# A change to a kernel

A Trainium2 kernel in raw Bass. Each change is traced through the code before it is run; then its result is given, and at the end why.

## The inputs

From the reference program:

~~~python
kernel_name = 'mk_conv_preact_d2_conv_nchw128_r4_5c31e9'
~~~

The reference program's inputs, by name, type and shape:

~~~text
x: float32 [4, 32, 64, 64]
L0_conv_conv_a_w: float32 [16, 32, 3, 3]
L0_conv_conv_a_b: float32 [16]
L0_conv_conv_b_w: float32 [16, 32, 3, 3]
L0_conv_conv_b_b: float32 [16]
L0_conv_bn_a_gamma: float32 [16]
L0_conv_bn_a_beta: float32 [16]
L0_conv_bn_a_mean: float32 [16]
L0_conv_bn_a_var: float32 [16]
L0_conv_bn_b_gamma: float32 [16]
L0_conv_bn_b_beta: float32 [16]
L0_conv_bn_b_mean: float32 [16]
L0_conv_bn_b_var: float32 [16]
L0_conv_att_a_w: float32 [1, 18, 1, 1]
L0_conv_att_a_b: float32 [1]
L0_conv_att_b_w: float32 [1, 18, 1, 1]
L0_conv_att_b_b: float32 [1]
L0_conv_att_bn_a_gamma: float32 [1]
L0_conv_att_bn_a_beta: float32 [1]
L0_conv_att_bn_a_mean: float32 [1]
L0_conv_att_bn_a_var: float32 [1]
L0_conv_att_bn_b_gamma: float32 [1]
L0_conv_att_bn_b_beta: float32 [1]
L0_conv_att_bn_b_mean: float32 [1]
L0_conv_att_bn_b_var: float32 [1]
L0_conv_attn_a_w: float32 [1, 4, 3, 3]
L0_conv_attn_b_w: float32 [1, 4, 3, 3]
L0_conv_scale1: float32 []
L0_conv_scale2: float32 []
L1_conv_offset_w: float32 [18, 32, 3, 3]
L1_conv_offset_b: float32 [18]
L1_conv_mod_w: float32 [9, 32, 3, 3]
L1_conv_mod_b: float32 [9]
L1_conv_weight: float32 [32, 32, 3, 3]
L1_conv_bias: float32 [32]
L1_conv_gamma: float32 [32]
L1_conv_beta: float32 [32]
~~~

## The kernel

This version passes the check below. Parts that the changes do not touch are left out, as marked.

~~~python
import concourse.bass as bass
from concourse import mybir
from contextlib import ExitStack
import itertools
import numpy as np
B, C, H, W = 4, 32, 64, 64
NPIX = H * W
KK = 9
BR = C // 2
P128 = B * C
PAD_T = 2
XR, XC = H + 6, W + 2
AR = H + 2
CH_ROWS = 8
NCH = H // CH_ROWS
HH = H // 2
NQ = HH // CH_ROWS
NT = B * HH
NOFF = 27
NCOL = B * NOFF
ATT_ROWS = KK * B * 2
POS_ROWS = KK * 4
MAP_ROWS = ATT_ROWS + POS_ROWS
IMLEN = H * AR
NATT = B * 2
NPOS = 4
GRP_ROWS = 3 * C
NPART = 3
NXP = NPART * B
SELK = NXP * 2 + 2
KW = KK * C
G3 = 3 * C
GW = KK * G3
ZPIECE = 10
ZLEAD = 6
ZSLOTS = HH + ZLEAD
KEPT = 14
X_ENDS = (0, 2, 4, 6, 7, 8)
BR_EPS, ATT_EPS, GN_EPS, BN_EPS = 1e-3, 1e-5, 1e-5, 1e-5
BANK = 512
CREDIT = 4
V_CB, V_GAMMA, V_BETA, V_MEAN, V_VAR, V_ATTW, V_SCALE, V_DBIAS, V_DGAMMA, V_DBETA = range(10)
A_WGH, A_WGW, A_B, A_GAMMA, A_BETA, A_MEAN, A_VAR = range(7)
def conv_deform_kernel(nc, d, scratch, out):
    f32 = mybir.dt.float32
    bf16 = mybir.dt.bfloat16
    ALU = mybir.AluOpType
    ACT = mybir.ActivationFunctionType
    AX = mybir.AxisListType
    ds = bass.ds
    ctx = ExitStack()
    with ctx:
        def sb(name, shape, dt=f32):
            return ctx.enter_context(nc.sbuf_tensor(name, shape, dt))
        def sem(name):
            return ctx.enter_context(nc.semaphore(name))
# ... lines 57 to 70 left out
        identh = sb("identh", [P128, P128], bf16)
# ... lines 72 to 96 left out
        def xrep_of(flat):
            return flat[0:3 * C, :].rearrange("p (b n) -> p b n", b=B)
        REP = B * CH_ROWS * XC
# ... lines 100 to 104 left out
            prod[:, :, :].rearrange("p a n -> p (a n)")[:, 0:REP],
            offs[:, :, :].rearrange("p y n -> p (y n)")[:, 0:REP],
            hy[:, :, :].rearrange("p n r -> p (n r)")[:, 0:REP],
            areg[:, 0:REP], areg[:, REP:2 * REP],
            free_p[:, 0:REP], free_p[:, REP:2 * REP])]
        xrep2 = [xrep_of(v) for v in (xrep_homes[i] for i in (0, 1, 2, 0, 1, 2, 1, 2))]
        REUSES = (None, None, None, 0, 1, 2, 4, 5)
        blkm = wreg[0:GRP_ROWS, KK * P128:(KK + 2) * P128].rearrange("p (s m) -> p s m", s=2)
        mapw = wreg[0:GRP_ROWS, (KK + 2) * P128:(KK + 5) * P128].rearrange("p (x m) -> p x m", x=3)
        tpart = wreg[:, :].bitcast(bf16)
        far_x = wreg[:, 0:6 * P128].rearrange("p (i k m) -> p i k m", i=2, k=3)
        far_z = wreg[:, 6 * P128:6 * P128 + 2 * KW].rearrange("p (i k o) -> p k i o", i=2, k=KK)
        far_p = wreg[:, 6 * P128 + 2 * KW:6 * P128 + 4 * KW].rearrange("p (k i o) -> p k i o", k=KK, i=2)
# ... lines 118 to 122 left out
        attrep = zflat[0:GRP_ROWS, 0:AR * AR].rearrange("p (r x) -> p r x", x=AR)
# ... lines 124 to 132 left out
        sel_far = far_tab[0:SELK, B * KW:].bitcast(bf16).rearrange("p (e n) -> p e n", n=P128)
        out_t = zflat[:, 0:NPIX]
        f_sb = preg[:, 0:2 * NPIX].bitcast(f32)
        px = preg[0:SELK, :].rearrange("p (k n) -> p k n", k=KK)
        acc = areg[:, 0:NPIX].rearrange("p (y b o) -> p y b o", y=HH, b=B)
        parts = areg[:, REP:REP + HH * NPART * B * KK // 2].bitcast(bf16)\
            .rearrange("p (y k q b) -> p y k q b", y=HH, k=KK, q=NPART)
        sig = dist[:, 0:2, 0:BANK]
        bstats = dist[:, 0, 0:NCH * 6].rearrange("p (c s) -> p c s", s=6)
        hyt = prod[:, :, :].rearrange("p a n -> p (a n)")[:, 0:HH * B * KK]
        ps = ctx.enter_context(nc.psum_tensor("ps", [P128, 8 * BANK], f32))
        x_loaded = [sem(f"x_loaded{i}") for i in range(len(X_ENDS) - 1)]
        xrep_ready = [sem(f"xrep_ready{c}") for c in range(NCH)]
# ... lines 146 to 164 left out
        attpad_zeroed = sem("attpad_zeroed")
# ... lines 166 to 173 left out
        pos_loaded = sem("pos_loaded")
# ... lines 175 to 189 left out
        off_ready = sem("off_ready")
# ... lines 191 to 193 left out
        tp_saved = sem("tp_saved")
        px_ready = sem("px_ready")
# ... lines 196 to 202 left out
        xparts_ready = sem("xparts_ready")
        xparts_stored = sem("xparts_stored")
# ... lines 205 to 239 left out
        def per_tile(ap):
            return ap.rearrange("p (y b k) -> p y b k", y=HH, b=B)
        HALF = W // 2
        ZH = KW // 2
        def dist_ps(bank):
            return ps[:, bank * BANK:(bank + 2) * BANK].rearrange("p (h n) -> p h n", h=2)[:, :, 0:KK * HALF]
        def zt_ps(bank):
            return ps[:, bank * BANK:(bank + 2) * BANK].rearrange("p (h n) -> p h n", h=2)\
                [:, :, KK * HALF:KK * HALF + ZH]
        PAIR_BANKS = (0, 2)
        TAPS = (range(0, BANK // G3), range(BANK // G3, KK))
        def g_ps(u, h):
            at = (4 + 2 * u + h) * BANK
            return ps[:, at:at + len(TAPS[h]) * G3].rearrange("p (k r o) -> p k r o", r=3, o=C)
# ... lines 254 to 256 left out
        def z_ps(u, bank=6):
            return ps[:, (bank + u) * BANK:(bank + u) * BANK + KW]
        LEAD_BANKS = (0, 0, 2, 2, 0, 0)
        def pair(row):
            return xpad[:, ds(row, 2, step=HH), :]
        def col(i, n=P128):
            return small[0:n, i:i + 1]
        MV, RSTD, BS, BB, MV2, RSTD2, MVB, SQ, MEANB, DB, SC, SH, T0, T1 = \
            0, 2, 3, 4, 5, 7, 8, 10, 11, 12, 14, 15, 16, 17
        ROOT_IN, ROOT_OUT, ROOT_TMP = 40, 44, 48
        PX_DMAS = KK
        NLATE = 3 + B + 4
        NREP = C * 3
        REPLEN = CH_ROWS * XC
        LOADS = [(q * CH_ROWS + (ZLEAD if q else 0), (q + 1) * CH_ROWS + ZLEAD) for q in range(NQ)]
        PIECES = [(q * ZPIECE, min((q + 1) * ZPIECE, ZSLOTS)) for q in range(NQ)]
        NORM1 = NCH // 2 + 1
        block = ctx.enter_context(nc.Block())
        SYNC_ROWS, ACT_ROWS, POOL_ROWS = range(0, 4), range(4, 8), range(8, 12)
        SYNC_ROWS2, ACT_ROWS2, POOL_ROWS2 = range(0, 5), range(5, 7), range(7, 12)
        def replicate(eng, c, rows, homes, done):
            for n in rows:
                b, dy = n // 3, n % 3
                r = c * CH_ROWS + PAD_T - 1 + dy
                eng.dma_start(homes[c][dy * C:(dy + 1) * C, b, :],
                              xpad[b * C:(b + 1) * C, r:r + CH_ROWS, :].rearrange("c r x -> c (r x)"))\
                    .then_inc(done[c], 16)
        def replicate2(eng, c, rows, done=rep2_ready):
            eng.wait_ge(norm2, c + 1)
            if REUSES[c] is not None:
                eng.wait_ge(cv_ready, REUSES[c] + 1)
            replicate(eng, c, rows, xrep2, done)
        FAR = H + 2
        FAR1 = 128
        def far_rows(eng, tile, turn):
            tiles, turns, code = (eng.alloc_register(n) for n in ("far_tiles", "far_turn", "far_code"))
            eng.reg_mov(tiles, 0)
            eng.reg_mov(turns, 0)
            eng.reg_load(code, next_far[0:1, 0:1])
            with eng.While(lambda: eng.snap(code, min_val=0, max_val=NT * FAR1) < NT * FAR1):
                now = eng.snap(code, min_val=0, max_val=NT * FAR1 - 1)
                t = eng.snap(now // FAR1, min_val=0, max_val=NT - 1)
                reach_t = eng.snap(now % FAR1, min_val=1, max_val=FAR)
                y, b = eng.snap(t // B, min_val=0, max_val=HH - 1), eng.snap(t % B, min_val=0, max_val=B - 1)
                tile(b, y, eng.snap(tiles, min_val=0, max_val=NT))
                eng.reg_add(tiles, tiles, 1)
                with eng.Fori(1, reach_t + 1) as e:
                    turn(b, y, e + 1, eng.snap(turns, min_val=0, max_val=NT * FAR))
                    eng.reg_add(turns, turns, 1)
                eng.reg_load(code, next_far[0:1, ds(t + 1, 1)])
        @block.sync
        def _(sync):
            for i, (c0, c1) in enumerate(zip(X_ENDS[:-1], X_ENDS[1:])):
                sync.dma_start(x_sb[:, c0 * BANK:c1 * BANK], d["x"][:, c0 * BANK:c1 * BANK])\
                    .then_inc(x_loaded[i], 16)
            for dy in range(3):
                sync.dma_start(w0[dy * C:(dy + 1) * C, :, :], d["w0"][:, 3 * dy:3 * dy + 3, :])\
                    .then_inc(w0_loaded, 16)
            for i in range(4):
                sync.dma_start(wz_rep[i * C:(i + 1) * C, :], d["wz"]).then_inc(wz_loaded, 16)
            sync.wait_ge(tables_zeroed, 4)
            for dy in range(3):
                for at, n, t0 in ((0, NATT, 0), (NATT, NPOS, ATT_ROWS)):
                    rows = slice(dy * C + at, dy * C + at + n)
                    sync.dma_start(rowm[rows, :], d["rowm"][t0:t0 + n, :]).then_inc(map_loaded, 16)
                    sync.dma_start(blkm[rows, :, :], d["blkm"][t0:t0 + n, :, :]).then_inc(map_loaded, 16)
            for c in range(NCH):
                sync.wait_ge(norm1, (c + 1) // 2 + 1)
# ... lines 325 to 333 left out
            sync.dma_start(identf[:, :], d["identf"]).then_inc(late_loaded, 16)
            sync.dma_start(identh[:, :], d["identh"].bitcast(bf16)).then_inc(late_loaded, 16)
            sync.dma_start(sel[:, :, :], d["sel"].bitcast(bf16)).then_inc(late_loaded, 16)
            sync.wait_ge(sig_used, NCH + CREDIT)
            sync.dma_start(px[SELK - 2:SELK, :, :], d["prow"].bitcast(bf16)).then_inc(px_ready, 16)
            def store_parts(q):
                sync.wait_ge(xparts_ready, q + 1)
                sync.wait_ge(xparts_low, q + 1)
                for b in range(B):
                    sync.dma_start(scratch.rearrange("(b q c) f -> b c q f", b=B, q=NPART)
                                   [b, :, :, PIECES[q][0] * P128:PIECES[q][1] * P128],
                                   xparts[b * C:(b + 1) * C, :, PIECES[q][0] * P128:PIECES[q][1] * P128])\
                        .then_inc(xparts_stored, 16)
            def load_piece(b, q):
                f0, f1 = LOADS[q][0] * P128, LOADS[q][1] * P128
                rows = scratch.rearrange("(b r) f -> b r f", b=B)[ds(b, 1), :, f0:f1]\
                    .rearrange("b r f -> (b r) f")
                sync.dma_start(xs_sb[0:NPART * C, f0:f1], rows).then_inc(xs_loaded, 16)
                sync.dma_start(xs_sb[NPART * C:P128, f0:f1], rows[0:C, :]).then_inc(xs_loaded, 16)
            def regroup_offsets(q0, q1, counted, taps=range(KK)):
                n = 2 * CH_ROWS * W
                g, at = q0 // 2, q0 % 2 * n
                sync.wait_ge(px_ready, 16 * (1 + counted))
                sync.wait_ge(tp_saved, q1 + CREDIT)
                for k in taps:
                    sync.dma_start(px[g * NXP:(g + 1) * NXP, k, at:at + (q1 - q0) * n],
                                   tpart[k * NXP:(k + 1) * NXP, q0 * n:q1 * n]).then_inc(px_ready, 16)
            def rows_for(*chunks):
                for c in chunks:
                    replicate2(sync, c, SYNC_ROWS2)
            rows_for(0, 1, 2, 3)
            store_parts(0)
            rows_for(4, 5)
            store_parts(1)
            rows_for(6, 7)
            regroup_offsets(0, 2, 0)
            store_parts(2)
            sync.wait_ge(off_ready, NCH)
            sync.wait_ge(xparts_stored, 16 * B * (NQ - 1))
            load_piece(0, 0)
            regroup_offsets(2, 3, PX_DMAS)
            store_parts(NQ - 1)
            regroup_offsets(3, 4, 2 * PX_DMAS)
            for q in range(1, NQ):
                sync.wait_ge(xs_loaded, 32 * q)
                if q == NQ - 1:
                    sync.wait_ge(xparts_stored, 16 * B * NQ)
                load_piece(0, q)
            with sync.Fori(1, B) as b:
                for q in range(NQ):
                    sync.wait_ge(zrow_made, b * HH + ((q + 1) * CH_ROWS - HH + 2))
                    sync.sem_inc(load_turns, 1)
                    sync.wait_ge(xs_loaded, b * (32 * NQ) + 32 * q)
                    sync.sem_inc(load_turns, 1)
                    load_piece(b, q)
            sync.wait_ge(far_zeroed, 2)
            for b in range(B):
# ... lines 391 to 400 left out
        @block.gpsimd
        def _(pool):
            pool.memset(xpad[:, :, :], 0.0).then_inc(xpad_zeroed, 1)
            pool.memset(attrep, 0.0).then_inc(attpad_zeroed, 1)
            pool.memset(woff[:, :, :], 0.0).then_inc(zeroed, 1)
            pool.memset(offbc[:, :], 0.0).then_inc(zeroed, 1)
            pool.wait_ge(attpad_zeroed, 1)
            for dy in range(3):
                at = dy * C + NATT
                pool.dma_start(attrep[at:at + NPOS, 1:1 + H, :].rearrange("p r x -> p (r x)"),
                               d["pos"][3 * dy * NPOS:(3 * dy + 1) * NPOS, :]).then_inc(pos_loaded, 16)
            for c in range(NCH):
                pool.wait_ge(norm1, (c + 1) // 2 + 1)
                replicate(pool, c, POOL_ROWS, xrep, xrep_last)
            def split_low_rows(q):
                n = PIECES[q][1] - PIECES[q][0]
                at = PIECES[q][0]
                src = xpad[:, at + HH:at + HH + n, 1:1 + W]
                rest = xrest[:, 0:n * P128].rearrange("p (n g x) -> p g n x", g=2, x=W)[:, 1]
                dst = [xparts[:, i, at * P128:(at + n) * P128]
                       .rearrange("p (n g x) -> p g n x", g=2, x=W)[:, 1] for i in range(NPART)]
                pool.tensor_copy(dst[0], src).then_inc(split_low, 1)
                pool.wait_ge(split_low, 3 * q + 1)
                if q:
                    pool.wait_ge(xparts_low, q)
                pool.tensor_tensor(rest, src, dst[0], ALU.subtract).then_inc(split_low, 1)
                pool.wait_ge(split_low, 3 * q + 2)
                pool.tensor_copy(dst[1], rest).then_inc(split_low, 1)
                pool.wait_ge(split_low, 3 * q + 3)
                pool.tensor_tensor(dst[2], rest, dst[1], ALU.subtract).then_inc(xparts_low, 1)
# ... lines 431 to 443 left out
            def far_stage(b, y, row, n):
                pool.wait_ge(far_zmade, n + CREDIT)
                pool.sem_inc(pool_turns, 1)
                for i in range(2):
# ... lines 448 to 458 left out
            for i in range(NT // 2):
                pool.wait_ge(g_used, 2 * i + 2 + CREDIT)
                for g in range(2):
                    slots = prod[:, i % 2 * 2 + g, :].rearrange("p (a n) -> p a n", a=C // 2)
# ... lines 463 to 468 left out
            pool.wait_ge(reach_ready, 2)
            pool.wait_ge(px_ready, 16 * (1 + 3 * PX_DMAS))
            far_rows(pool, lambda b, y, n: None, far_stage)
        @block.tensor
        def _(pe):
            pe.wait_ge(w0_loaded, 16 * 3)
            def conv_chunk(c, u):
                pe.wait_ge(xrep_ready[c], 16 * (len(SYNC_ROWS) + len(ACT_ROWS)))
                pe.wait_ge(xrep_last[c], 16 * len(POOL_ROWS))
                rows = xrep[c].rearrange("p b (r x) -> p b r x", x=XC)
                for dx in range(3):
                    for b in range(B):
                        mm = pe.matmul(ps[b * C:(b + 1) * C, u * BANK:(u + 1) * BANK], w0[:, dx, :],
                                       rows[:, b, :, dx:dx + W], start=dx == 0, stop=dx == 2,
                                       tile_position=(0, b * C))
                mm.then_inc(conv_ready, 1)
            def att_chunk(c, u):
                pe.wait_ge(f_ready, c + (1 + CREDIT))
                pe.wait_ge(att_saved, 2 * c + (CREDIT - 2))
                if c >= 2:
                    pe.wait_ge(att_shifted, c - 1)
                pe.matmul(ps[0:GRP_ROWS, (2 + u) * BANK:(3 + u) * BANK], attw[:, :],
                          f_sb[:, ds(c * BANK, BANK)], start=True, stop=True).then_inc(att_ready, 1)
            def map_chunk(c, u):
                last = min(c + 2, NCH)
                pe.wait_ge(att_saved, 2 * last + CREDIT)
                pe.wait_ge(att_shifted, last)
                pe.wait_ge(sig_ready, c + (CREDIT - 1))
                for dx in range(3):
                    mm = pe.matmul(ps[:, (4 + u) * BANK:(5 + u) * BANK], mapw[:, dx, :],
                                   attrep[:, c * CH_ROWS + 1:(c + 1) * CH_ROWS + 1, dx:dx + W],
                                   start=dx == 0, stop=dx == 2)
                mm.then_inc(map_ready, 1)
            conv_chunk(0, 0)
            pe.wait_ge(attw_ready, 1)
            for c in range(NCH - 1):
                pe.wait_ge(f_ready, c + CREDIT)
                conv_chunk(c + 1, (c + 1) % 2)
                att_chunk(c, c % 2)
                if c == 2:
                    pe.wait_ge(mapw_ready, 1)
                    pe.wait_ge(pos_loaded, 16 * 3)
                if c >= 2:
                    map_chunk(c - 2, c % 2)
# ... lines 513 to 515 left out
            def keep_clock(n):
                for _ in range(n):
                    pe.matmul(ps[:, 7 * BANK:8 * BANK], mapw[:, 0, :],
                              wreg[0:GRP_ROWS, KK * P128:KK * P128 + BANK], start=True, stop=True)
            pe.wait_ge(late_loaded, 16 * NLATE)
            def distance(b, y, bank=0):
                w = sel[:, ds(b, 1), :].rearrange("p a n -> p (a n)")
                for h in range(2):
                    mm = pe.matmul(dist_ps(bank)[:, h, :], w, px[:, :, ds(y * W + h * HALF, HALF)],
                                   start=True, stop=True)
                mm.then_inc(dist_made, 1)
            def conv2_chunk(c):
                pe.wait_ge(rep2_ready[c], 16 * (len(SYNC_ROWS2) + len(ACT_ROWS2)))
                pe.wait_ge(rep2_last[c], 16 * len(POOL_ROWS2))
                if c >= 2:
                    pe.wait_ge(cv_saved, c - 1)
                rows = xrep2[c].rearrange("p b (r x) -> p b r x", x=XC)
                for dx in range(3):
                    for b in range(B):
                        mm = pe.matmul(ps[b * C:(b + 1) * C, c % 2 * BANK:(c % 2 + 1) * BANK], woff[:, dx, :],
                                       rows[:, b, :, dx:dx + W], start=dx == 0, stop=dx == 2,
                                       tile_position=(0, b * C))
                mm.then_inc(cv_ready, 1)
            def turn_chunk(c):
                pe.wait_ge(cv_saved, c + 1)
                if c >= 2:
                    pe.wait_ge(off_saved, c - 1)
                for i in range(4):
                    mm = pe.transpose(ps[:, (2 + c % 2) * BANK + i * P128:(2 + c % 2) * BANK + (i + 1) * P128],
                                      offc[:, c % 2, i * P128:(i + 1) * P128], identf[:, :])
                mm.then_inc(off_ready, 1)
            def parts_quarter(q):
                pe.wait_ge(parts_ready, q + 1)
                pe.wait_ge(tp_saved, q + CREDIT)
                for i in range(CH_ROWS):
                    mm = pe.transpose(tp_ps[:, i * P128:(i + 1) * P128],
                                      parts[:, ds(q * CH_ROWS + i, 1), :, :, :]
                                      .rearrange("p y k q b -> p (y k q b)"), identh[:, :])
                mm.then_inc(tp_ready, 1)
            keep_clock(4)
            pe.wait_ge(st_ready, 2 * NCH - 1)
            keep_clock(4)
            for c in range(NCH):
                conv2_chunk(c)
# ... lines 560 to 565 left out
            def keep_clock_short(n):
                for _ in range(n):
                    pe.matmul(ps[:, 5 * BANK:6 * BANK], identh[0:SELK, :], tpart[0:SELK, 0:BANK],
                              start=True, stop=True)
            keep_clock_short(2)
            pe.wait_ge(reach_in, NQ)
            pe.transpose(ps[:, 6 * BANK:6 * BANK + P128], reach[:, :], identf[:, :]).then_inc(reach_t, 1)
            keep_clock_short(5)
            parts_quarter(NQ - 1)
            pe.wait_ge(reach_col, 1)
            pe.matmul(ps[0:1, 7 * BANK:7 * BANK + P128], reach_c[:, 1:2], identf[:, :],
                      start=True, stop=True).then_inc(reach_row, 1)
            pe.wait_ge(px_ready, 16 * (1 + 2 * PX_DMAS))
            pe.wait_ge(off_saved, NCH)
            distance(0, 0, PAIR_BANKS[0])
            pe.wait_ge(reach_read, 1)
            distance(0, 1, PAIR_BANKS[1])
            def z_row(n, u, bank=6):
                for i in range(2):
                    mm = pe.matmul(z_ps(u, bank), xs_sb[:, ds(n * P128, P128)], wzp[:, i, :],
                                   start=i == 0, stop=i == 1)
                return mm
# ... lines 588 to 590 left out
                def tap(g, k):
                    s = slice(g * W, (g + 1) * W)
                    return pe.matmul(out(k)[s], w[s, k, :], z(k)[s], start=True, stop=True,
                                     tile_position=(g * W, g * W))
# ... lines 595 to 603 left out
            for b in range(B):
                pe.wait_ge(xs_loaded, b * (32 * NQ) + 32)
                pe.wait_ge(zrow_saved, b * HH + CREDIT)
                pe.wait_ge(dist_ready, b * HH + 3)
                for j in range(ZLEAD):
# ... lines 609 to 611 left out
                for y in range(0, HH, 2):
                    t = b * HH + y
                    if y % CH_ROWS == 0:
                        q = y // CH_ROWS
                        pe.wait_ge(xs_loaded, (b * NQ + q + 1) * 32)
                        if t == CH_ROWS:
                            pe.wait_ge(px_ready, 16 * (1 + 3 * PX_DMAS))
                    pe.wait_ge(dist_ready, t + 3)
                    pe.wait_ge(zrow_saved, t + CREDIT)
                    if y == 0:
                        pe.wait_ge(lead_saved, (b + 1) * ZLEAD)
# ... lines 623 to 632 left out
                    def tap(u, g, k):
                        s, h = slice(g * W, (g + 1) * W), k // len(TAPS[0])
                        return pe.matmul(g_ps(g, h)[u * W:(u + 1) * W, k - TAPS[h][0], :, :], hx[s, (t + u) % 4, k, :],
                                         z_sb[s, y + u + k // 3:y + u + k // 3 + 3, k * C:(k + 1) * C],
                                         start=True, stop=True, tile_position=(g * W, u * W))
# ... lines 638 to 650 left out
            def far_tile(b, y, n):
                pe.wait_ge(dist_ready, n + (NT + 3))
                pe.wait_ge(far_loaded, 16 * (B + 2))
                half = pe.snap(y // (HH // 2), min_val=0, max_val=1)
                first = pe.snap((y % (HH // 2)) * 2, min_val=0, max_val=HH - 2)
                for i in range(2):
                    for h in range(2):
                        w = sel_far[:, ds(b * 4 + half * 2 + h, 1), :].rearrange("p a n -> p (a n)")
                        mm = pe.matmul(dist_ps(0)[:, i, :], w, px[:, :, ds(first * W + (h * W + i * HALF), HALF)],
                                       start=h == 0, stop=h == 1)
                mm.then_inc(dist_made, 1)
            def far_turn(b, y, row, n):
# ... lines 663 to 669 left out
                pe.wait_ge(far_zsaved, n + 1)
                pe.wait_ge(far_used, n + CREDIT)
                pe.sem_inc(pe_turns, 1)
                def out(k):
                    h = k // len(TAPS[0])
                    return far_ps[h][:, k - TAPS[h][0], :, :]
                sample(out, hx[:, 0], lambda k: far_z[:, k, :, :]).then_inc(far_made, 1)
            pe.wait_ge(acc_ready, NT)
            pe.wait_ge(zrow_saved, NT + CREDIT)
            pe.wait_ge(px_ready, 16 * (1 + 3 * PX_DMAS))
            far_rows(pe, far_tile, far_turn)
            pe.wait_ge(acc_final, 1)
# ... lines 682 to 696 left out
        def _(act):
# ... lines 698 to 702 left out
            for dy in range(3):
                act.dma_start(attm[:, dy * C:dy * C + NATT], d["attm"]).then_inc(params_loaded, 16)
            act.dma_start(tile_code[:, :], d["tcode"]).then_inc(map_loaded, 16)
            for dy in range(3):
# ... lines 707 to 711 left out
            def root(i, n=P128, w=1):
                act.wait_ge(root_in, i + 1)
                act.activation(small[0:n, ROOT_OUT:ROOT_OUT + w], small[0:n, ROOT_IN:ROOT_IN + w],
                               ACT.Sqrt).then_inc(root_done, 1)
# ... lines 716 to 723 left out
            def save_branches(c, u):
                act.wait_ge(conv_ready, c + 1)
                act.activation(f_sb[:, ds(c * BANK, BANK)], ps[:, u * BANK:(u + 1) * BANK],
                               ACT.Identity, bias=col(BB), scale=col(BS)).then_inc(f_ready, 1)
            def sigmoid_map(c, u):
                act.wait_ge(map_ready, c + 1)
                act.wait_ge(sig_used, c + (CREDIT - 1))
                act.activation(sig[:, u, :], ps[:, (4 + u) * BANK:(5 + u) * BANK], ACT.Sigmoid)\
                    .then_inc(sig_ready, 1)
            def shift_att(c, u):
                act.wait_ge(att_ready, c + 1)
                act.activation(attrep[2 * C:2 * C + NATT, c * CH_ROWS:(c + 1) * CH_ROWS, 1:1 + W],
                               ps[2 * C:2 * C + NATT, (2 + u) * BANK:(3 + u) * BANK]
                               .rearrange("p (r x) -> p r x", x=W), ACT.Copy).then_inc(att_shifted, 1)
            act.wait_ge(attpad_zeroed, 1)
            for c in range(NCH):
                if c < NCH // 2:
# ... lines 741 to 754 left out
            def distance(t, bank=0):
                act.activation(hx[:, t % 4, :, :].rearrange("p k (h x) -> p h k x", h=2),
                               dist_ps(bank).rearrange("p h (k x) -> p h k x", k=KK), ACT.Abs)\
                    .then_inc(dist_ready, 1)
            def weights(t):
                act.activation(dist[:, t % 4, :], dist[:, t % 4, :],
                               ACT.Relu, bias=rbias[:, 0:1], scale=-1.0).then_inc(hx_ready, 1)
            def offsets(q):
                rows = ds(q * CH_ROWS, CH_ROWS)
                act.wait_ge(off_saved, 2 * q + 2)
                act.activation(mod_v[:, rows], mod_v[:, rows], ACT.Sigmoid).then_inc(mod_ready, 1)
                for r in range(3):
                    act.activation(per_tile(hy[:, :, r])[:, rows], oy_v[:, rows], ACT.Abs,
                                   bias=rbias[:, r:r + 1]).then_inc(hya_ready, 1)
            def save_parts(q):
                rows = ds(q * CH_ROWS, CH_ROWS)
                act.wait_ge(tp_ready, q + 1)
                act.activation(tpart[0:NPART * B * KK, q * CH_ROWS * P128:(q + 1) * CH_ROWS * P128], tp_ps,
                               ACT.Copy).then_inc(tp_saved, 1)
            def save_conv2(c):
                act.wait_ge(cv_ready, c + 1)
                if c >= 2:
                    act.wait_ge(off_ready, c - 1)
                act.activation(offc[:, c % 2, :], ps[:, c % 2 * BANK:(c % 2 + 1) * BANK],
                               ACT.Identity, bias=offbc[:, :]).then_inc(cv_saved, 1)
            def save_offsets(c):
                act.wait_ge(off_ready, c + 1)
                act.activation(offs[:, 4 * c:4 * c + 4, :].rearrange("p t (b n) -> p t b n", b=B),
                               ps[:, (2 + c % 2) * BANK:(3 + c % 2) * BANK]
                               .rearrange("p (t b r) -> p t b r", t=4, b=B)[:, :, :, 0:NOFF],
                               ACT.Copy).then_inc(off_saved, 1)
# ... lines 786 to 788 left out
            for c in range(NCH):
# ... lines 790 to 792 left out
                if c >= 1:
                    save_offsets(c - 1)
                if c >= 2 and c % 2 == 0:
                    offsets(c // 2 - 1)
                if c in (5, 7):
                    save_parts((c - 5) // 2)
            save_offsets(NCH - 1)
            offsets(NQ - 1)
            save_parts(NQ - 2)
            save_parts(NQ - 1)
            for u in range(2):
                act.wait_ge(dist_made, u + 1)
                distance(u, PAIR_BANKS[u])
            for u in range(2):
                act.wait_ge(dist_ready, u + 2)
                weights(u)
            for b in range(B):
                act.wait_ge(xparts_stored, 16 * B * (NQ - 1))
                for j in range(ZLEAD):
                    act.wait_ge(lead_made, b * ZLEAD + (j + 1))
                    act.activation(z_sb[:, j, :], z_ps(j % 2, LEAD_BANKS[j]), ACT.Copy).then_inc(lead_saved, 1)
                for y in range(0, HH, 2):
                    t = b * HH + y
                    if t == CH_ROWS:
                        act.wait_ge(xparts_stored, 16 * B * NQ)
                    both = ps[:, :].rearrange("p (a h n) -> p a h n", h=2, n=BANK)[:, 0:2, :, :]
                    slot = (t + 2) % 4
                    if t >= 2:
                        act.wait_ge(g_ready, t + 3)
                    act.wait_ge(dist_made, t + 4)
# ... lines 823 to 830 left out
            def far_tile(b, y, n):
                act.wait_ge(dist_made, n + (NT + 3))
                act.wait_ge(hx_ready, n + (NT + 3))
                distance(0)
                act.wait_ge(dist_ready, n + (NT + 4))
                weights(0)
            def far_turn(b, y, row, n):
                act.wait_ge(far_zmade, n + (1 + CREDIT))
                for i in range(2):
                    save = act.activation(far_z[:, :, i, :],
                                          z_ps(i).rearrange("p (k o) -> p k o", k=KK), ACT.Copy)
                save.then_inc(far_zsaved, 1)
# ... lines 843 to 855 left out
        def _(vector):
            links = 0
            roots = 0
            def chain(ins):
                nonlocal links
                links += 1
                ins.then_inc(vchain, 1)
                vector.wait_ge(vchain, links)
            def rstd(dst, var, eps):
                nonlocal roots
                n, w = dst.shape
                v, r, t = (small[0:n, i:i + w] for i in (ROOT_IN, ROOT_OUT, ROOT_TMP))
                vector.tensor_scalar(v, var, eps, None, ALU.add).then_inc(root_in, 1)
                roots += 1
                vector.wait_ge(root_done, roots)
                chain(vector.reciprocal(dst, r))
                chain(vector.tensor_tensor(t, dst, dst, ALU.mult))
                chain(vector.scalar_tensor_tensor(t, t, -0.5, v, ALU.mult, ALU.mult))
                chain(vector.scalar_tensor_tensor(dst, t, 1.5, dst, ALU.add, ALU.mult))
# ... lines 875 to 910 left out
            R = GRP_ROWS
# ... lines 912 to 914 left out
            M_ATT, M_GH, M_GW, M_PR, M_ONE = (rowm[:, i:i + 1] for i in range(5))
# ... lines 916 to 944 left out
            for i, group, part in ((0, slice(0, 3 * C), 0), (0, slice(3 * C, 4 * C), 1),
                                   (1, slice(0, C), 2), (1, slice(C, 2 * C), 1)):
                vector.tensor_copy(wzp[group, i, :], wz_parts[group, part, :]).then_inc(wzp_ready, 1)
            vector.wait_ge(attpad_zeroed, 1)
            def save_att(c, u):
                vector.wait_ge(att_ready, c + 1)
                for dy in range(2):
                    r = c * CH_ROWS + 2 - dy
                    vector.tensor_copy(attrep[dy * C:dy * C + NATT, r:r + CH_ROWS, 1:1 + W],
                                       ps[dy * C:dy * C + NATT, (2 + u) * BANK:(3 + u) * BANK]
                                       .rearrange("p (r x) -> p r x", x=W)).then_inc(att_saved, 1)
            def add_branches(c):
                u, x_c = c % 2, x_sb[:, c * BANK:(c + 1) * BANK]
                vector.wait_ge(sig_ready, c + 1 + CREDIT)
                if c >= 2:
                    vector.wait_ge(x1_ready, c - 1)
                vector.scalar_tensor_tensor(prod[:, u, 0:BANK], sig[:, u, :], p_(V_SCALE),
                                            f_sb[:, c * BANK:(c + 1) * BANK],
                                            ALU.mult, ALU.mult).then_inc(sig_used, 1)
                if c > 0:
                    statistics(c - 1)
                vector.wait_ge(sig_used, c + 1 + CREDIT)
                vector.tensor_tensor(x_c, prod[:, u, 0:BANK], x_c, ALU.add).then_inc(x1_ready, 1)
            def statistics(c):
                vector.wait_ge(x1_ready, c + 1)
                vector.bn_stats(stats[:, c, :], x_sb[:, c * BANK:(c + 1) * BANK]).then_inc(st_ready, 1)
# ... lines 971 to 986 left out
            def link(ins, q, n):
                ins.then_inc(quarter_link, 1)
                vector.wait_ge(quarter_link, q * links_q + (n + 1))
            def split_rows(q, step):
                n = PIECES[q][1] - PIECES[q][0] if isinstance(q, int) else ZPIECE
                src = xpad[:, ds(q * ZPIECE, n), 1:1 + W]
                rest = xrest[:, 0:n * P128].rearrange("p (n g x) -> p g n x", g=2, x=W)[:, 0]
                dst = [xparts[:, i, ds(q * (ZPIECE * P128), n * P128)]
                       .rearrange("p (n g x) -> p g n x", g=2, x=W)[:, 0] for i in range(NPART)]
                if step > 0:
                    vector.wait_ge(split, q * 3 + step)
                if step == 0:
                    vector.tensor_copy(dst[0], src).then_inc(split, 1)
                elif step == 1:
                    vector.tensor_tensor(rest, src, dst[0], ALU.subtract).then_inc(split, 1)
                elif step == 2:
                    vector.tensor_copy(dst[1], rest).then_inc(split, 1)
                else:
                    vector.tensor_tensor(dst[2], rest, dst[1], ALU.subtract).then_inc(xparts_ready, 1)
            def offsets(q):
                y = q * CH_ROWS
                for step in range(4):
                    split_rows(q, step)
                vector.wait_ge(off_saved, q * 2 + 2)
                rows = ds(y, CH_ROWS)
                vector.tensor_reduce(reach[:, :].rearrange("p (y b) -> p y b", b=B)[:, rows],
                                     oy_v[:, rows], AX.X, ALU.max,
                                     apply_absolute_value=True).then_inc(reach_in, 1)
                rest = hyt[:, 0:CH_ROWS * B * KK].rearrange("p (y b k) -> p y b k", y=CH_ROWS, b=B)
                part = [parts[:, rows, :, i, :].rearrange("p y k b -> p y b k") for i in range(NPART)]
                link(vector.tensor_copy(part[0], ox_v[:, rows]), q, 0)
                link(vector.tensor_tensor(rest, ox_v[:, rows], part[0], ALU.subtract), q, 1)
                link(vector.tensor_copy(part[1], rest), q, 2)
                vector.tensor_tensor(part[2], rest, part[1], ALU.subtract).then_inc(parts_ready, 1)
            def vertical_weights(q):
                rows = ds(q * CH_ROWS, CH_ROWS)
                vector.wait_ge(mod_ready, q + 1)
                for r in range(3):
                    hyr = per_tile(hy[:, :, r])[:, rows]
                    vector.wait_ge(hya_ready, q * 3 + (r + 1))
                    link(vector.tensor_scalar(hyr, hyr, -1.0, 0.0, ALU.add, ALU.min), q, 3 + r)
                    vector.scalar_tensor_tensor(hyr, hyr, -2.0, mod_v[:, rows], ALU.mult, ALU.mult)\
                        .then_inc(hy_ready, 1)
            vector.wait_ge(norm2, NCH)
            with vector.Fori(0, NQ - 1) as q:
                offsets(q)
                vertical_weights(q)
            offsets(NQ - 1)
            vector.wait_ge(reach_t, 1)
            chain(vector.tensor_reduce(reach_c[:, 0:1], ps[:, 6 * BANK:6 * BANK + P128], AX.X, ALU.max))
            chain(vector.tensor_scalar(reach_c[:, 1:2], reach_c[:, 0:1], float(FAR - 1), None, ALU.min))
# ... lines 1038 to 1054 left out
            vector.tensor_copy(next_far[:, :], far_code[:, 1, 0:NT + 1]).then_inc(reach_ready, 2)
            vector.wait_ge(hy_ready, NQ * 3)
            vector.wait_ge(xparts_low, NQ)
            def weigh(i, turn):
                b, y = i // (HH // 2), i % (HH // 2)
# ... lines 1060 to 1072 left out
            def add_up(i, g):
                b, y = i // (HH // 2), i % (HH // 2)
                vector.wait_ge(folded, 2 * i + g + 1)
                here = acc[:, y + g * (HH // 2), b, :].rearrange("p (a e) -> p a e", e=2)
                vector.tensor_reduce(here, prod[:, i % 2 * 2 + g, :]
                                     .rearrange("p (a n e) -> p a e n", a=C // 2, e=2)[:, :, :, 0:KEPT],
                                     AX.X, ALU.add).then_inc(acc_ready, 1)
# ... lines 1080 to 1087 left out
            def far_tile(b, y, n):
                vector.memset(far_r[:, :], 1.0).then_inc(far_turns, 1)
# ... lines 1090 to 1147 left out
def _lay_out(i):
# ... lines 1149 to 1152 left out
    def bf(v):
        return (np.ascontiguousarray(v, f).view(np.uint32) >> 16).astype(np.uint16)
    d = {"x": a["x"].reshape(P128, NPIX)}
    taps = lambda w: np.ascontiguousarray(w.reshape(w.shape[0], w.shape[1], KK))
# ... lines 1157 to 1163 left out
    d["vec"] = np.tile(np.stack(cols, 1), (B, 1))
    ow, ob = L1("offset_w"), L1("offset_b")
    d["woff"] = taps(np.concatenate([ow[0::2], ow[1::2], L1("mod_w")])).transpose(1, 2, 0)
    d["offb"] = np.tile(np.concatenate([ob[0::2], ob[1::2], L1("mod_b")]), (P128, B))
# ... lines 1168 to 1171 left out
    d["attp"] = np.tile(np.array(per, f).T[None], (MAP_ROWS, 1, 1))
    tap = np.concatenate([np.repeat(np.arange(KK), B * 2), np.repeat(np.arange(KK), 4)])
    chan = np.concatenate([np.zeros(ATT_ROWS, int), np.tile([1, 2, 3, 0], KK)])
    attn = np.stack([taps(L0("attn_a_w"))[0], taps(L0("attn_b_w"))[0]])
    d["attt"] = np.stack([attn[:, 0, tap], attn[:, chan, tap]]).transpose(2, 0, 1)
    kind = np.concatenate([np.zeros(ATT_ROWS, int), np.tile([1, 2, 3, 4], KK)])
# ... lines 1178 to 1180 left out
    rb = np.concatenate([np.tile(np.repeat(np.arange(B), 2), KK), np.full(POS_ROWS, -1)])
    rbr = np.concatenate([np.tile([0, 1], KK * B), np.full(POS_ROWS, -1)])
# ... lines 1183 to 1193 left out
    pos = np.zeros((4, AR, AR), f)
# ... lines 1195 to 1203 left out
        for part in range(NPART):
# ... lines 1205 to 1214 left out
def kernel(**inputs):
# ... lines 1216 to 1220 left out
    for name, v in data.items():
        arrays[f"in_{name}"] = v
        aps[name] = nc.dram_tensor(f"in_{name}", v.shape, mybir.dt.from_np(v.dtype),
                                   kind="ExternalInput").ap()
    out = nc.dram_tensor("out", (P128, NPIX), mybir.dt.float32, kind="ExternalOutput").ap()
    scratch = nc.dram_tensor("scratch", (B * NPART * C, ZSLOTS * P128), mybir.dt.bfloat16).ap()
# ... lines 1227 to 1230 left out
~~~

## The check

Each version is built for the chip and then run in the instruction-level simulator with its race detector on. The run must end, and the outputs must be finite and agree with the reference within bounds. A version can fail by a data race, a semaphore race, a deadlock, NaN or inf, wrong values, a read of memory that it has not written, or a refusal by the build. The simulator fills memory that was never written with NaN and refuses most reads of bytes that still belong to an earlier tile.

## Change 1, to the kernel above

~~~diff
--- before.py
+++ after.py
@@ -108,6 +108,7 @@
             areg[:, 0:REP], areg[:, REP:2 * REP],
             free_p[:, 0:REP], free_p[:, REP:2 * REP])]
         xrep2 = [xrep_of(v) for v in (xrep_homes[i] for i in (0, 1, 2, 0, 1, 2, 1, 2))]
+        SYNC_TAPS = 5
         REUSES = (None, None, None, 0, 1, 2, 4, 5)
         blkm = wreg[0:GRP_ROWS, KK * P128:(KK + 2) * P128].rearrange("p (s m) -> p s m", s=2)
         mapw = wreg[0:GRP_ROWS, (KK + 2) * P128:(KK + 5) * P128].rearrange("p (x m) -> p x m", x=3)
@@ -136,7 +137,7 @@
         px = preg[0:SELK, :].rearrange("p (k n) -> p k n", k=KK)
         acc = areg[:, 0:NPIX].rearrange("p (y b o) -> p y b o", y=HH, b=B)
         parts = areg[:, REP:REP + HH * NPART * B * KK // 2].bitcast(bf16)\
-            .rearrange("p (y k q b) -> p y k q b", y=HH, k=KK, q=NPART)
+            .rearrange("p (y q b k) -> p y q b k", y=HH, k=KK, q=NPART)
         sig = dist[:, 0:2, 0:BANK]
         bstats = dist[:, 0, 0:NCH * 6].rearrange("p (c s) -> p c s", s=6)
         hyt = prod[:, :, :].rearrange("p a n -> p (a n)")[:, 0:HH * B * KK]
@@ -304,6 +305,13 @@
                     turn(b, y, e + 1, eng.snap(turns, min_val=0, max_val=NT * FAR))
                     eng.reg_add(turns, turns, 1)
                 eng.reg_load(code, next_far[0:1, ds(t + 1, 1)])
+        def regroup_offsets(eng, q0, q1, taps=range(KK)):
+            n = 2 * CH_ROWS * W
+            g, at = q0 // 2, q0 % 2 * n
+            eng.wait_ge(tp_saved, q1 + CREDIT)
+            for k in taps:
+                eng.dma_start(px[g * NXP:(g + 1) * NXP, k, at:at + (q1 - q0) * n],
+                              tpart[ds(k, NXP, step=KK), q0 * n:q1 * n]).then_inc(px_ready, 16)
         @block.sync
         def _(sync):
             for i, (c0, c1) in enumerate(zip(X_ENDS[:-1], X_ENDS[1:])):
@@ -350,34 +358,26 @@
                     .rearrange("b r f -> (b r) f")
                 sync.dma_start(xs_sb[0:NPART * C, f0:f1], rows).then_inc(xs_loaded, 16)
                 sync.dma_start(xs_sb[NPART * C:P128, f0:f1], rows[0:C, :]).then_inc(xs_loaded, 16)
-            def regroup_offsets(q0, q1, counted, taps=range(KK)):
-                n = 2 * CH_ROWS * W
-                g, at = q0 // 2, q0 % 2 * n
-                sync.wait_ge(px_ready, 16 * (1 + counted))
-                sync.wait_ge(tp_saved, q1 + CREDIT)
-                for k in taps:
-                    sync.dma_start(px[g * NXP:(g + 1) * NXP, k, at:at + (q1 - q0) * n],
-                                   tpart[k * NXP:(k + 1) * NXP, q0 * n:q1 * n]).then_inc(px_ready, 16)
             def rows_for(*chunks):
                 for c in chunks:
                     replicate2(sync, c, SYNC_ROWS2)
             rows_for(0, 1, 2, 3)
             store_parts(0)
-            rows_for(4, 5)
+            rows_for(4, 5, 6, 7)
             store_parts(1)
-            rows_for(6, 7)
-            regroup_offsets(0, 2, 0)
+            regroup_offsets(sync, 0, 2)
+            sync.wait_ge(off_ready, NCH)
+            sync.wait_ge(xparts_stored, 16 * B * 2)
+            load_piece(0, 0)
+            sync.wait_ge(px_ready, 16 * (1 + PX_DMAS))
+            regroup_offsets(sync, 2, 3, range(0, SYNC_TAPS))
             store_parts(2)
-            sync.wait_ge(off_ready, NCH)
-            sync.wait_ge(xparts_stored, 16 * B * (NQ - 1))
-            load_piece(0, 0)
-            regroup_offsets(2, 3, PX_DMAS)
             store_parts(NQ - 1)
-            regroup_offsets(3, 4, 2 * PX_DMAS)
+            sync.wait_ge(px_ready, 16 * (1 + 2 * PX_DMAS))
+            regroup_offsets(sync, 3, 4)
+            sync.wait_ge(xparts_stored, 16 * B * NQ)
             for q in range(1, NQ):
                 sync.wait_ge(xs_loaded, 32 * q)
-                if q == NQ - 1:
-                    sync.wait_ge(xparts_stored, 16 * B * NQ)
                 load_piece(0, q)
             with sync.Fori(1, B) as b:
                 for q in range(NQ):
@@ -404,14 +404,15 @@
             pool.memset(attrep, 0.0).then_inc(attpad_zeroed, 1)
             pool.memset(woff[:, :, :], 0.0).then_inc(zeroed, 1)
             pool.memset(offbc[:, :], 0.0).then_inc(zeroed, 1)
-            pool.wait_ge(attpad_zeroed, 1)
-            for dy in range(3):
-                at = dy * C + NATT
-                pool.dma_start(attrep[at:at + NPOS, 1:1 + H, :].rearrange("p r x -> p (r x)"),
-                               d["pos"][3 * dy * NPOS:(3 * dy + 1) * NPOS, :]).then_inc(pos_loaded, 16)
             for c in range(NCH):
                 pool.wait_ge(norm1, (c + 1) // 2 + 1)
                 replicate(pool, c, POOL_ROWS, xrep, xrep_last)
+                if c == 2:
+                    pool.wait_ge(attpad_zeroed, 1)
+                    for dy in range(3):
+                        at = dy * C + NATT
+                        pool.dma_start(attrep[at:at + NPOS, 1:1 + H, :].rearrange("p r x -> p (r x)"),
+                                       d["pos"][3 * dy * NPOS:(3 * dy + 1) * NPOS, :]).then_inc(pos_loaded, 16)
             def split_low_rows(q):
                 n = PIECES[q][1] - PIECES[q][0]
                 at = PIECES[q][0]
@@ -550,7 +551,7 @@
                 for i in range(CH_ROWS):
                     mm = pe.transpose(tp_ps[:, i * P128:(i + 1) * P128],
                                       parts[:, ds(q * CH_ROWS + i, 1), :, :, :]
-                                      .rearrange("p y k q b -> p (y k q b)"), identh[:, :])
+                                      .rearrange("p y q b k -> p (y q b k)"), identh[:, :])
                 mm.then_inc(tp_ready, 1)
             keep_clock(4)
             pe.wait_ge(st_ready, 2 * NCH - 1)
@@ -797,8 +798,10 @@
                 if c in (5, 7):
                     save_parts((c - 5) // 2)
             save_offsets(NCH - 1)
+            save_parts(NQ - 2)
+            act.wait_ge(px_ready, 16 * (1 + PX_DMAS))
+            regroup_offsets(act, 2, 3, range(SYNC_TAPS, KK))
             offsets(NQ - 1)
-            save_parts(NQ - 2)
             save_parts(NQ - 1)
             for u in range(2):
                 act.wait_ge(dist_made, u + 1)
@@ -995,6 +998,8 @@
                        .rearrange("p (n g x) -> p g n x", g=2, x=W)[:, 0] for i in range(NPART)]
                 if step > 0:
                     vector.wait_ge(split, q * 3 + step)
+                if step == 1 and q:
+                    vector.wait_ge(xparts_ready, q)
                 if step == 0:
                     vector.tensor_copy(dst[0], src).then_inc(split, 1)
                 elif step == 1:
@@ -1005,15 +1010,13 @@
                     vector.tensor_tensor(dst[2], rest, dst[1], ALU.subtract).then_inc(xparts_ready, 1)
             def offsets(q):
                 y = q * CH_ROWS
-                for step in range(4):
-                    split_rows(q, step)
                 vector.wait_ge(off_saved, q * 2 + 2)
                 rows = ds(y, CH_ROWS)
                 vector.tensor_reduce(reach[:, :].rearrange("p (y b) -> p y b", b=B)[:, rows],
                                      oy_v[:, rows], AX.X, ALU.max,
                                      apply_absolute_value=True).then_inc(reach_in, 1)
                 rest = hyt[:, 0:CH_ROWS * B * KK].rearrange("p (y b k) -> p y b k", y=CH_ROWS, b=B)
-                part = [parts[:, rows, :, i, :].rearrange("p y k b -> p y b k") for i in range(NPART)]
+                part = [parts[:, rows, i, :, :] for i in range(NPART)]
                 link(vector.tensor_copy(part[0], ox_v[:, rows]), q, 0)
                 link(vector.tensor_tensor(rest, ox_v[:, rows], part[0], ALU.subtract), q, 1)
                 link(vector.tensor_copy(part[1], rest), q, 2)
@@ -1028,6 +1031,9 @@
                     vector.scalar_tensor_tensor(hyr, hyr, -2.0, mod_v[:, rows], ALU.mult, ALU.mult)\
                         .then_inc(hy_ready, 1)
             vector.wait_ge(norm2, NCH)
+            for q in range(NQ):
+                for step in range(4):
+                    split_rows(q, step)
             with vector.Fori(0, NQ - 1) as q:
                 offsets(q)
                 vertical_weights(q)
~~~

### Trace

**Step 1. The hunks in order.**
- `SYNC_TAPS = 5`: a new constant.
- `parts`: the bf16 view in `areg` goes from (y k q b) to (y q b k).
- `regroup_offsets`: now shared, takes `eng`, loses its `px_ready` wait, and reads `tpart` rows `ds(k, NXP, step=KK)`.
- Sync program: `rows_for`, `store_parts`, regroups and loads are reordered; the `px_ready` waits become explicit; the `xparts_stored` waits become 16\*B\*2 and 16\*B\*NQ.
- Pool: the `pos` DMAs into `attrep` move into the replicate loop at `c == 2`.
- PE: the transpose operand is flattened in the new order.
- ACT: `save_parts(NQ - 2)` moves up, followed by a `px_ready` wait, taps 5..8 of quarter 2, then `offsets(NQ - 1)`.
- Vector: `split_rows` leaves `offsets(q)` for a static loop before it, with a new wait on `xparts_ready`; `part` is indexed in the new layout.

**Step 2. Does the new layout still deliver the same rows to `px`?** Before, the transposed row was k\*12 + q\*4 + b, and tap k took rows 12k..12k+11, in (q, b) order. Now the row is q\*36 + b\*9 + k = 9\*(4q+b) + k. Tap 0 reads rows 0, 9, ..., 99; tap 4 reads 4, 13, ..., 103; tap 8 reads 8, 17, ..., 107. There are 12 rows each, again in (q, b) order, and 107 is inside the 108 rows that `save_parts` writes. The partition stride sits in dim 0 of a DMA pattern, which is where the Trainium skill's DMA page says the partition is taken from. `parts[:, rows, i, :, :]` has the shape (p, y, b, k), matching `ox_v[:, rows]`. The PE flattening names the same order, so 108 columns go in as before. The values agree.

**Step 3. Do the `px_ready` counts stay exact?** The `prow` DMA gives 16. `regroup_offsets(sync, 0, 2)` no longer waits for it and adds 9\*16, so 160 is the total of all that is issued. Rows 24..25 (`prow`) and 0..11 (g=0) are disjoint, so no order is needed between them. Sync then waits for 160 before its five taps of quarter 2. ACT waits for 160 before its four.

Can ACT's 160 be met by sync's later taps? Those are issued only after 160 is already reached, so no. Nine taps bring 304. Sync waits `16 * (1 + 2 * PX_DMAS)` = 304 before quarter 3, so PE's wait at 304 has only one possible set of increments. The last regroup reaches 448, the figure PE and Pool wait for. These hold.

**Step 4. Does ACT's new order deadlock?** `save_parts(2)` waits for `tp_ready` 3, thus `parts_ready` 3, thus vector `offsets(2)`, which follows `vertical_weights(1)` and needs `off_saved` 6. ACT has issued `offsets(1)` at c=4 and `save_offsets(5)` at c=6, both earlier. The PE call for quarter 2 is among the left-out lines 560 to 565; the latest thing it could stand behind there, `turn_chunk(7)`, needs `cv_saved` 8 and `off_saved` 6, both given before ACT reaches this point. The 160 needs sync's first regroup, with `tp_saved` 2+CREDIT from ACT's saves at c=5 and c=7, plus `store_parts(0)` and `(1)`, which wait on vector and Pool only. No printed cycle appears.

**Step 5. Vector splits.** For q=0..3 the `split` waits are 3q+step: 1, 2, 3 at q=0; 10, 11, 12 at q=3. `xrest` is reused by each q; the write at step 1 now waits `xparts_ready >= q`, which the last reader of the previous piece increments. That closes the reuse. `PIECES[3]` is (30, 38), n=8, within 38 slots. What `xparts` and `xrest` alias is in left-out lines, so the earlier writes cannot be checked further.

**Step 6. Pool `pos` DMAs.** They are issued after chunk 2's replication, whose `norm1` wait is 2. PE first wants `pos_loaded` 48 at c == 2, after `conv_chunk(3)`. Pool's part of chunk 2 and the `pos` DMAs come ahead of Pool's chunk 3, so PE's order is served. The memset of `attrep` is still waited on. Rows NATT..NATT+3 of each group are disjoint from the attention rows. No fault.

**Step 7. `xparts_stored`.** Each `store_parts(q)` issues B=4 DMAs of +16, so 64 per piece. The new waits on sync:
- `sync.wait_ge(xparts_stored, 16 * B * 2)` = 128, when only pieces 0 and 1 have been issued. That is exact, and `load_piece(0, 0)` reads slots 0..13, within pieces 0 and 1 (0..19).
- `sync.wait_ge(xparts_stored, 16 * B * NQ)` = 256 before the other loads, which is exact.

Who else waits on it? ACT, unchanged: `act.wait_ge(xparts_stored, 16 * B * (NQ - 1))` = 192 before the first `z_sb` write, and 256 at `t == CH_ROWS`.

Before the change, sync itself waited for 192 between `store_parts(2)` and `store_parts(NQ - 1)`. Thus 192 could only mean pieces 0, 1 and 2. That wait is gone. Now the lines are `store_parts(2)` and then directly `store_parts(NQ - 1)`, whose only waits are `xparts_ready` 4 and `xparts_low` 4. Those come from vector and Pool splits and say nothing about piece 2's DMAs having landed.

So from 128, eight DMAs of 16 can be in flight together on one semaphore. The value 192 can be met by any mixture, for example two DMAs of piece 2 and two of piece 3. The skill's DMA page says that completion is not FIFO per issuing engine, and that two DMAs in flight sharing one semaphore let a wait pass on the wrong increments.

**Step 8. Does something else order ACT's 192 behind piece 2?** ACT reaches it after `dist_made` 2. PE's `distance` waits for `px_ready` 304, which counts taps issued before `store_parts(2)`. `reach_read` comes from the vector's reach work, which waits on no store. Nor is `store_parts(NQ - 1)` held back until ACT has passed: nothing ACT signals there stands in its way. Sync's later 256 comes too late to help ACT's wait. Nothing closes this; ACT's separate waits at 192 and 256 before writing `z_sb` also suggest that those bytes overlap `xparts`, though the alias itself is in left-out lines.

**Step 9. Weighing.** Layout, tap split, vector reuse and `pos` loads hold. The remaining fault is the intermediate wait at 192 on `xparts_stored`, which increments of two unordered groups can now meet. It follows from program structure alone and is independent of timing. Whether a data race on the `z_sb` bytes would be its consequence rests on left-out lines. The forecast is that the race detector reports a semaphore race.

Verdict before the run: it fails with a semaphore race (chance of passing: 10 in 100).

### Result

The version failed with a semaphore race.

~~~text
SemaphoreRace: Activation (I-5288) waits for semaphore $192 xparts_stored >= 192, which can be met by SP (I-219) (incremented it to 144), SP (I-220) (incremented it to 160), SP (I-221) (incremented it to 176), SP (I-222) (incremented it to 192) and also by SP (I-225) (incremented it to 208), SP (I-226) (incremented it to 224), SP (I-227) (incremented it to 240), SP (I-228) (incremented it to 256): on hardware the wait may pass after either.
~~~

## Trying a fix

Steps 7 and 8 found this fault: ACT's 192 on `xparts_stored` is met by piece 2 (I-219 to I-222) or by piece 3 (I-225 to I-228). The SP wait for 192, which change 1 removed, has to return before `store_parts(NQ - 1)`.

~~~diff
--- before.py
+++ after.py
@@ -373,4 +373,5 @@
             regroup_offsets(sync, 2, 3, range(0, SYNC_TAPS))
             store_parts(2)
+            sync.wait_ge(xparts_stored, 16 * B * (NQ - 1))
             store_parts(NQ - 1)
             sync.wait_ge(px_ready, 16 * (1 + 2 * PX_DMAS))
~~~

Only twelve DMAs, 12 * 16 = 192, are issued when SP waits, so piece 3's increments come after every increment that ACT's wait counts. Piece 2's DMAs depend on nothing behind the new wait, so no deadlock arises. The remaining risk is a hidden data race: `load_piece(0, 0)` still runs after 128 only, and the vector splits run earlier, over memory whose aliases lie in left-out lines. The counts on `px_ready` hold by step 3, so a pass is likely. Chance of passing: 85 in 100.

The patched version passed the check.

The run confirms that the restored SP wait removes the semaphore race and that no data race or deadlock shows in the simulator; it was not run on a chip. The patch cures the fault. It gives up issuing piece 3's stores while piece 2's are in flight. "has to return" is too strong: raising ACT's first wait to `16 * B * NQ` would also leave it one possible set of increments.

## Why change 1 failed

The message shows the rule: an increment that a wait did not count, and by which it can also be met, must be ordered after that wait, or after the increments that the wait counted. Piece 3's increments were ordered after neither. Before the change, sync's own wait at 192 kept piece 3 from being issued until piece 2 had landed.

The Trainium skill's DMA page says such a wait on a chip can pass before the earlier DMA has landed. Whether a `z_sb` write would then overwrite bytes still being stored rests on left-out lines. Harm on a chip is unclear, and not run.

The trace in hindsight. The forecast was right. Step 7 decided it: the wait at 192, with pieces 2 and 3 both in flight from 128.

Step 8 is false where it says `px_ready` 304 "counts taps issued before `store_parts(2)`". Of the 18 taps, sync issues 9 + 5 = 14 before `store_parts(2)`, and ACT issues the other 4, unordered with it. The conclusion stands, since none of them orders piece 2's completion.

The overlap of `z_sb` with `xparts` in step 8, and the places of PE's quarters in step 4, rested on left-out lines. The patched version keeps the layout, tap split, `pos` move and vector order, and its pass settles the doubts of steps 2 to 6 for the simulator.

To carry over. When a change drops a wait that stood between two groups of DMAs on one semaphore, check every wait at an intermediate count: the later group's increments may now meet it, unless they are still ordered after that wait or after the increments that it counts.
